# A change to a kernel

A Trainium2 kernel in raw Bass for eight cores. Each change is traced through the code before it is run; then its result is given, and at the end why.

## The inputs

The reference program's inputs, by name, type and shape, before any split over the cores:

~~~text
x: float32 [4, 512, 512]
ctx_2048: float32 [4, 512, 512]
L0_attn_Wq: float32 [512, 512]
L0_attn_bq: float32 [512]
L0_attn_Wk: float32 [512, 512]
L0_attn_bk: float32 [512]
L0_attn_Wv: float32 [512, 512]
L0_attn_bv: float32 [512]
L0_attn_Wo: float32 [512, 512]
L0_attn_bo: float32 [512]
L0_ffn_gate_w: float32 [2816, 512]
L0_ffn_down_w: float32 [512, 1408]
L0_ffn_gate_norm_w: float32 [512]
L0_ffn_down_norm_w: float32 [1408]
L1_attn_W_qkv: float32 [512, 6144]
L1_attn_conv_w: float32 [6144, 1, 4]
L1_attn_W_z: float32 [512, 2048]
L1_attn_W_b: float32 [512, 16]
L1_attn_W_a: float32 [512, 16]
L1_attn_dt_bias: float32 [16]
L1_attn_A_log: float32 [16]
L1_attn_norm_weight: float32 [128]
L1_attn_W_out: float32 [2048, 512]
L1_xattn_Wh: float32 [4, 128, 128]
L1_xattn_wg_w: float32 [512, 512]
L1_xattn_wo_w: float32 [512, 512]
L1_xattn_gn_gamma: float32 [512]
L1_xattn_gn_beta: float32 [512]
L1_ffn_Wc: float32 [1024, 512]
L1_ffn_temperature: float32 []
L1_ffn_genes: float32 [1024, 64]
L1_ffn_Wd: float32 [512, 64]
L1_ffn_Wu: float32 [512, 64]
L1_ffn_norm_w: float32 [512]
L1_ffn_scale: float32 []
~~~

## The kernel

This version passes the check below. Parts that the changes do not touch are left out, as marked.

~~~python
from contextlib import ExitStack
import numpy as np
import concourse.bass as bass
from concourse import mybir
F32 = mybir.dt.float32
BF16 = mybir.dt.bfloat16
ALU = mybir.AluOpType
ACT = mybir.ActivationFunctionType
AX = mybir.AxisListType
P = 128
CORES = 8
B, SEQ, D = 4, 512, 512
OWN = SEQ // CORES
# ... lines 14 to 16 left out
TILES = B * TPB
ROUND = 1.5 * 2.0 ** 23
FIRST_LEVEL = 5
(C_IDENT, C_AFTER, C_UPTO, C_NOTYET, C_HEADS, C_ONES) = range(6)
# ... lines 21 to 23 left out
class Steps:
    def __init__(self, sem, names):
        self.sem, self.names, self.last = sem, list(names), -1
        assert len(set(self.names)) == len(self.names)
    def start(self):
        return self.sem, len(self.names)
    def step(self, name):
        self.last = (self.last + 1) % len(self.names)
        assert self.names[self.last] == name, (self.names[self.last], name)
        return self.sem, 1
    def now(self, i, name):
        return self.sem, max(i * len(self.names) + len(self.names) + self.names.index(name) + 1, 1)
    def before(self, i, name):
        return self.now(i - 1, name)
def each(name, n):
    return [f"{name}{i}" for i in range(n)]
def wide(ap, n):
    return ap.unsqueeze(2).to_broadcast([ap.shape[0], ap.shape[1], n])
def linear_attention(nc, A, x_tok, squares, columns, psum):
    FIRST_BANK = 6
    with ExitStack() as ctx:
        def sb(name, shape, dt=F32):
            return ctx.enter_context(nc.sbuf_tensor("la_" + name, shape, dt))
# ... lines 47 to 50 left out
        x_t = [sb(f"x_t{d}", [P, KT, SEQ]) for d in range(2)]
        q_t, q_relu = sb("q_t", [P, KT, SEQ]), sb("q_relu", [P, KT, SEQ])
        k_lin, k_tok, v_tok = sb("k_lin", [P, TPB, D]), sb("k_tok", [P, TPB, D]), sb("v_tok", [P, TPB, KT, P + 1])
# ... lines 54 to 58 left out
        def sem(name):
            return ctx.enter_context(nc.semaphore("la_" + name))
        rows_in, x_t_in = sem("rows_in"), [sem(f"x_t_in{d}") for d in range(2)]
# ... lines 62 to 75 left out
        def _(sp):
# ... lines 77 to 89 left out
        def _(pe):
# ... lines 91 to 156 left out
        def _(act):
# ... lines 158 to 194 left out
        def _(pool):
# ... lines 196 to 211 left out
        def _(dve):
# ... lines 213 to 255 left out
def fetch_ternary(engine, A, raw, raw_in):
    for n in range(raw.shape[1]):
        src = A["gate_t"][n * P:(n + 1) * P, :] if n < KT else A["down_pieces"][n - KT]
        engine.dma_start(raw[:, n, :], src).then_inc(raw_in[n], 16)
def cross_attention(nc, A, x_tok, squares, columns, psum, raw, raw_in, w_tern, w_mean, inv_rms):
    G = P // 64
    with ExitStack() as ctx:
        def sb(name, shape, dt=F32):
            return ctx.enter_context(nc.sbuf_tensor("xa_" + name, shape, dt))
# ... lines 265 to 270 left out
        ident = squares[:, C_IDENT, :]
        groups = [(j, g) for j in range(KT) for g in range(G)]
        def sem(name):
            return ctx.enter_context(nc.semaphore("xa_" + name))
# ... lines 275 to 278 left out
        pe_turn = Steps(sem("pe_turn"), [f"turn{j}{g}" for j, g in groups])
# ... lines 280 to 287 left out
        _, N, WIDTH = w_tern.shape
# ... lines 289 to 298 left out
        def has(t):
            return 0 <= t < TILES
# ... lines 301 to 303 left out
        def _(sp):
# ... lines 305 to 312 left out
        def _(pool):
# ... lines 314 to 320 left out
            def add(t):
                pool.wait_ge(*scaled_did.now(t, "did"))
                pool.wait_ge(*mixed_did.now(t, "did"))
                pool.tensor_tensor(x_tok[:, t, :], x_tok[:, t, :], mixed[:, :], ALU.add).then_inc(*res_did.step("did"))
# ... lines 325 to 331 left out
        def _(pe):
            for e in (scored, pe_turn, pe_mix, pe_tern):
                pe.sem_inc(*e.start())
            def scores(t, j):
# ... lines 336 to 403 left out
        def _(act):
# ... lines 405 to 477 left out
        def _(dve):
# ... lines 479 to 501 left out
                dve.tensor_tensor(mixed[:, :], mix_bank[:, :], spread[:, :], ALU.mult).then_inc(*mixed_did.step("did"))
# ... lines 503 to 577 left out
def ternary_ffn(nc, A, x_tok, squares, columns, psum, w_tern, w_mean, inv_rms):
    INTER = A["down_t"].shape[0]
    IT = INTER // P
    CHUNK = INTER // 4
    S = 2
    with ExitStack() as ctx:
        def sb(name, shape, dt=F32):
            return ctx.enter_context(nc.sbuf_tensor("tf_" + name, shape, dt))
        gate_norm, down_norm = sb("gate_norm", [P, D]), sb("down_norm", [P, INTER])
        ident, live = sb("ident", [P, P], BF16), sb("live", [P, TILES])
        xn, xq = [sb(f"xn{s}", [P, D]) for s in range(S)], [sb(f"xq{s}", [P, D], BF16) for s in range(S)]
        xq_t = [sb(f"xq_t{s}", [P, KT, P], BF16) for s in range(S)]
        tanh = [sb(f"tanh{k}", [P, CHUNK]) for k in range(2)]
# ... lines 591 to 604 left out
        def sem(name):
            return ctx.enter_context(nc.semaphore("tf_" + name))
        norms_in, ident_ready, std_did, rstd_did, shift_did = (sem(n) for n in ("norms_in", "ident_ready", "std_did", "rstd_did", "shift_did"))
        PAIRS = TILES // S
# ... lines 609 to 617 left out
        dve_input, dve_gate, dve_output = (Steps(sem(n), names) for n, names in (
# ... lines 619 to 625 left out
        def has(i):
            return 0 <= i < PAIRS
        @block.sync
        def _(sp):
# ... lines 630 to 633 left out
        def _(pool):
# ... lines 635 to 662 left out
        def _(pe):
# ... lines 664 to 724 left out
        def _(act):
# ... lines 726 to 812 left out
        def _(dve):
# ... lines 814 to 863 left out
            def sums(i, s):
# ... lines 865 to 908 left out
            for t in range(DVE_TILES):
                dve.tensor_scalar(x_tok[:, t, :], x_tok[:, t, :], all_moments[:, t, 0:1], rstd[:, t:t + 1],
                                  ALU.subtract, ALU.mult)
def delta_attention(nc, A, x_tok, x_own, squares, columns, psum, later):
    H, C, S, TAPS, HP = 16, TPB, 2, 4, P // 2
    PAIRS = H * B // S
    Q, K, V, Z = range(4)
    HALO = OWN + TAPS - 1
    Z0 = 2 ** FIRST_LEVEL
    NB = P // Z0
# ... lines 919 to 924 stand in the diff
        x_t = outer.enter_context(nc.sbuf_tensor("da_x_t", [P, KT, B, SEQ], F32))
        sum_q = outer.enter_context(nc.sbuf_tensor("da_sum_q", [P, OWN_TILES, H], F32))
# ... lines 927 to 931 left out
        w_out = x_t[:, :, :, :].rearrange("p c b n -> p (c b) n")
        with ExitStack() as ctx:
            def sb(name, shape, dt=F32):
                return ctx.enter_context(nc.sbuf_tensor("da_" + name, shape, dt))
            def sem(name):
                return ctx.enter_context(nc.semaphore("da_" + name))
            def two(name, shape, dt=F32):
                return [sb(f"{name}{s}", shape, dt) for s in range(S)]
            ident = squares[:, C_IDENT, :]
            dt_bias, neg_a = sb("dt_bias", [P, H]), sb("neg_a", [P, H])
            taps = sb("taps", [P, H, 3 * TAPS])
# ... lines 943 to 949 stand in the diff
            v_feat, half_tanh = two("v_feat", [P, SEQ]), two("half_tanh", [P, SEQ])
            sums, eps_sums, inv_sums = (sb(n, [P, S, C]) for n in ("sums", "eps_sums", "inv_sums"))
# ... lines 952 to 962 stand in the diff
            outer_product = sb("outer_product", [BLOCKS, Z0 * Z0 // 4])
            p_t = [sb(f"p_t{d}", [P, S, OWN]) for d in range(2)]
            rest, delta, state, rhs = (two(n, [P, P]) for n in ("rest", "delta", "state", "rhs"))
            o_state = sb("o_state", [P, P])
            conv_q, square_q = sb("conv_q", [P, B, OWN]), sb("square_q", [P, B, OWN])
            q_own = [sb(f"q_own{d}", [P, B, OWN]) for d in range(HEADS)]
            z_gate = [sb(f"z_gate{d}", [P, OWN_TILES, P]) for d in range(HEADS)]
            project_bank, turn_bank = psum[0:2], psum[2]
            invert_bank, scan_bank, side_bank = psum[3:5], psum[5:7], psum[7]
            first, second = ([bank[:, n * P:(n + 1) * P] for bank in scan_bank] for n in range(2))
            within, recalled, scores = (side_bank[:, n * P:(n + 1) * P] for n in range(3))
# ... lines 974 to 988 stand in the diff
            pe_out = Steps(sem("pe_out"), ["out"])
            pe_query = Steps(sem("pe_query"), ["q", "z", "norms"])
            act_project = staged("act", "project", ["tap_k", "tanh_k", "tap_v", "tanh_v"])
            act_turn = staged("act", "turn", ["k_tok", "sums", "v_tok"])
            act_root = Steps(sem("act_root"), ["root"])
            act_invert = staged("act", "invert", ["yt5", "yt6"])
            act_side = Steps(sem("act_side"), each("decay", S))
            act_scan = staged("act", "scan", ["rest0", "rest1", "rest2", "delta"])
            act_query = Steps(sem("act_query"), ["tap", "tanh", "square", "tanh_z"])
# ... lines 998 to 1002 left out
            dve_invert = staged("dve", "invert", ["t5", "u5", "u_left", "u_right", "u_decay"])
            dve_scores = Steps(sem("dve_scores"), ["p_t"])
# ... lines 1005 to 1012 stand in the diff
            grams_out, u_in = ([sem(f"{n}{d}") for d in range(2)] for n in ("grams_out", "u_in"))
            block = ctx.enter_context(nc.Block())
            def blocks(ap):
                return ap.rearrange("p (c n) -> p c n", n=P)
# ... lines 1017 to 1019 left out
            def has(i):
                return 0 <= i < PAIRS
            def at(i, s):
                return i // 2, i % 2 * 2 + s
            def chunks_of(i, s, ap):
                h, b = at(i, s)
                return ap[:, b * C:(b + 1) * C, h]
            def chunk_of(i, s, c, ap):
                h, b = at(i, s)
                return ap[:, b * C + c, h:h + 1]
            def own_rows(s):
                return slice(s * OWN, (s + 1) * OWN)
            def keys(i, s, c):
# ... lines 1033 to 1038 stand in the diff
                return scales[:, i % SCALES, s, which, c:c + 1]
            @block.sync
            def _(sp):
                sp.dma_start(w_ba, A["w_ba"].rearrange("(c p) n -> p c n", p=P)).then_inc(once_in, 16)
                sp.dma_start(dt_bias[:, :], A["dt_bias"].partition_broadcast(P)).then_inc(once_in, 16)
                sp.dma_start(neg_a[:, :], A["a_log"].partition_broadcast(P)).then_inc(once_in, 16)
                sp.dma_start(taps[:, :, :], A["conv"].rearrange("p (h k) -> p h k", h=H)).then_inc(once_in, 16)
                sp.dma_start(norm_col[:, :], A["norm_col"]).then_inc(once_in, 16)
                for b in range(B):
                    sp.dma_start(x_own[own_rows(b % S), b // S, :], x_tok[P - OWN:P, b * C + C - 1, :]).then_inc(own_in, 16)
                def weights_of(h):
                    if h >= 2:
                        sp.wait_ge(*pe_project[1].now(2 * (h - 2) + 1, "v"))
# ... lines 1052 to 1057 stand in the diff
                def grams_of(i):
                    for s in range(S):
                        sp.wait_ge(*dve_turn[s].now(i, "n_t"))
# ... lines 1061 to 1078 left out
                def inverse_of(i):
                    for s in range(S):
                        sp.wait_ge(*pe_scan[s].now(i - 2, "w3"))
                    if i < 2:
                        sp.wait_ge(*pool_pre.now(0, f"zero{i}"))
                    for n in range(NB):
                        sp.dma_start(diagonal(u_both[i % 2], n), inverses[i % 2, n].rearrange("q r n -> r q n")).then_inc(u_in[i % 2], 16)
                for h in range(2):
                    weights_of(h)
                sp.wait_ge(*act_pre.now(0, "decay"))
# ... lines 1089 to 1100 stand in the diff
                        blocks_of(it // 2)
                    if it % 2 == 1 and has(it - 2):
                        inverse_of(it - 2)
                sp.wait_ge(*pe_project[1].now(PAIRS - 1, "v"))
                sp.wait_ge(*pe_query.now(H - 1, "z"))
# ... lines 1106 to 1112 stand in the diff
                    if n >= 8:
                        pe.wait_ge(*(dve_pre if n % 2 else act_pre).now(0, f"x_t{n - 8}"))
                    for j in range(C):
                        mm = pe.transpose(psum[n % 8][:, j * P:(j + 1) * P], x_tok[:, b * C + j, c * P:(c + 1) * P], ident)
                    mm.then_inc(*pe_pre.step(f"x_t{n}"))
                pe.wait_ge(*act_pre.now(0, f"x_t{TILES - 2}"))
                pe.wait_ge(*dve_pre.now(0, f"x_t{TILES - 1}"))
                def gates_and_decays():
# ... lines 1121 to 1127 left out
                    for c in range(C):
                        mm = pe.transpose(psum[7][:, c * P:(c + 1) * P], ba_rows[:, c * P:(c + 1) * P], ident)
                    mm.then_inc(*pe_pre.step("turn_ba"))
                def decay_sums():
                    pe.wait_ge(*dve_pre.now(0, "g_log"))
                    for out, which in ((psum[4][:, 0:TILES * H], C_UPTO), (psum[4][:, TILES * H:2 * TILES * H], C_AFTER),
                                       (psum[5][:, 0:TILES * H], C_ONES)):
# ... lines 1135 to 1141 stand in the diff
                        if c == 0 and n == 0:
                            pe.wait_ge(w_in[h % 2], 16 * (h // 2 + 1))
                            pe.wait_ge(*dve_project[s].now(i - 1, "tap_v3"))
                            if s == 0:
                                pe.wait_ge(*(dve_query.now(i // 2, "tap3") if i % 2 else dve_query.now(i // 2 - 1, "z_gate")))
# ... lines 1147 to 1163 left out
                def turn_v(i, s):
                    pe.wait_ge(*dve_project[s].now(i, "silu_v"))
                    pe.wait_ge(*(act_turn[0].now(i, "v_tok") if s else dve_turn[1].now(i, "n_t")))
                    for c in range(C):
                        mm = pe.transpose(turn_bank[:, c * P:(c + 1) * P], v_feat[s][:, c * P:(c + 1) * P], ident)
                    mm.then_inc(*pe_turn[s].step("v"))
                def norms(h):
                    pe.wait_ge(*act_query.now(h, "square"))
                    for t in range(OWN_TILES):
# ... lines 1173 to 1191 stand in the diff
                        pe.wait_ge(*dve_turned.now(i, "t"))
                        pe.wait_ge(*dve_invert[s].now(i - 1, "u_decay"))
                    else:
                        pe.wait_ge(*dve_invert[s].now(i, "u5"))
                    for left, right in pairs_of(l):
                        for c in range(C):
                            mm = pe.matmul(out[right, c * z:(c + 1) * z], n_t(i, s)[left, c, right], t_[left, s, c, 0:z],
                                           start=True, stop=True)
                    mm.then_inc(*pe_invert[s].step(f"yt{l}"))
                def off_both(i, s, l):
# ... lines 1202 to 1204 left out
                    if l == 5:
                        _, right = pairs_of(l)[0]
                        for c in range(C):
                            pe.matmul(out[right, (C + c) * z:(C + c + 1) * z], u[right, c, right], y[s][right, c, :],
                                      start=True, stop=True)
                    for left, right in pairs_of(l):
                        for c in range(C):
                            mm = pe.matmul(out[left, C * HP + c * z:C * HP + (c + 1) * z], y[s][right, c, :],
# ... lines 1213 to 1219 stand in the diff
                        mm = pe.matmul(scores[:, own_rows(s)], keys(i, s, C - 1), q_own[h % HEADS][:, b, :], start=True, stop=True)
                    mm.then_inc(*pe_scores.step("qk"))
                def weigh(i, s, c):
                    if c:
                        pe.wait_ge(*dve_scan[s].now(i, f"rhs{c}"))
                    else:
                        pe.wait_ge(*dve_invert[s].now(i, "u_decay"))
                        pe.wait_ge(*act_turn[s].now(i, "v_tok"))
                        pe.wait_ge(*act_scan[s].now(i - 1, "delta"))
                    pe.matmul(second[s], inverse(i, s)[:, c, :], rhs[s][:, :] if c else v_tok[i % VALUES][:, s, 0, :],
                              start=True, stop=True).then_inc(*pe_scan[s].step(f"w{c}"))
                def grow(i, s, c):
                    pe.wait_ge(*act_scan[s].now(i, f"rest{c}"))
                    pe.matmul(first[s], k_tok[i % TOKENS][:, s, c, :], rest[s][:, :], start=True, stop=True) \
                        .then_inc(*pe_scan[s].step(f"grow{c}"))
                def recall(i, s, c):
                    pe.wait_ge(*dve_scan[s].now(i, f"state{c - 1}"))
# ... lines 1237 to 1245 stand in the diff
                        pe.matmul(within[own_rows(s), :], p_t[i % 2][:, s, :], delta[s][:, :], start=True, stop=True)
                        mm = pe.matmul(recalled[own_rows(s), :], q_own[h % HEADS][:, b, :], state[s][:, :], start=True, stop=True)
                    mm.then_inc(*pe_out.step("out"))
# ... lines 1249 to 1263 left out
                for it in range(PAIRS + SOLVED + 1):
# ... lines 1265 to 1272 left out
                    if it == SOLVED:
                        pe.wait_ge(own_in, 32 * B)
                    products(0, 0, 0, 1)
                    scan(r, weigh, 0)
                    products(0, 0, 2, 3)
# ... lines 1278 to 1292 stand in the diff
                    products(0, 1, 0, 1)
                    scan(r, recall, 2)
# ... lines 1295 to 1299 left out
                    scan(r, grow, 2)
                    scan(n, off_both, 5)
# ... lines 1302 to 1309 stand in the diff
                        gram(a, 1)
                    scan(n, off_left, 6)
                    if has(a):
                        if a % 2 == 0:
                            own_queries(a // 2)
                        else:
# ... lines 1316 to 1321 stand in the diff
                        norms(a // 2)
                    if has(n):
                        queries(n)
                    if has(a):
                        turn_v(a, 0)
            @block.scalar
# ... lines 1328 to 1335 stand in the diff
                def gates_and_decays():
                    act.wait_ge(once_in, 80)
                    act.activation(neg_a[:, :], neg_a[:, :], ACT.Exp).then_inc(*act_pre.step("neg_a"))
                    act.wait_ge(*pe_pre.now(0, "ba"))
                    act.activation(ba_rows, psum[6][:, :], ACT.Copy).then_inc(*act_pre.step("ba_rows"))
                    act.wait_ge(*pe_pre.now(0, "turn_ba"))
                    act.activation(gains[:, 0, :, :].rearrange("p (b c) h -> p b c h", b=B),
                                   psum[7][:, :].rearrange("p (c b n) -> p b c n", c=C, b=B)[:, :, :, 0:H],
                                   ACT.Tanh, scale=0.5).then_inc(*act_pre.step("tanh"))
                    act.wait_ge(*dve_pre.now(0, "g_in"))
                    act.activation(g_abs[:, :, :], g_in[:, :, :], ACT.Abs).then_inc(*act_pre.step("abs"))
                    act.wait_ge(*act_pre.now(0, "abs"))
                    act.activation(g_exp[:, :, :], g_abs[:, :, :], ACT.Exp, scale=-1.0).then_inc(*act_pre.step("exp"))
                    act.wait_ge(*act_pre.now(0, "exp"))
                    act.activation(g_abs[:, :, :], g_exp[:, :, :], ACT.Ln, bias=columns[:, V_ONE:V_ONE + 1]) \
# ... lines 1351 to 1360 stand in the diff
                    if n == 0:
                        act.wait_ge(*pe_scan[s].now(i - KEYS, "state_k3"))
                    else:
                        act.wait_ge(*pe_turn[s].now(i - 1, "v"))
                    act.activation(v_feat[s][:, :] if n else k_feat[i % KEYS][:, s, :], project_bank[s][:, :], ACT.Copy,
                                   scale=taps[:, h, (K + n) * TAPS + 3:(K + n) * TAPS + 4]).then_inc(*act_project[s].step(f"tap_{name}"))
                def tanh(i, s, n, name):
# ... lines 1368 to 1390 left out
                def turned_v(i, s):
                    act.wait_ge(*pe_turn[s].now(i, "v"))
                    act.wait_ge(*dve_scan[s].now(i - VALUES, "rhs3"))
                    act.wait_ge(*act_root.now(i, "root"))
                    for c in range(C):
                        did = act.activation(v_tok[i % VALUES][:, s, c, :], turn_bank[:, c * P:(c + 1) * P], ACT.Copy,
# ... lines 1397 to 1405 stand in the diff
                    for left, right in pairs_of(l):
                        did = act.activation(y[right, :, :], invert_bank[s][right, 0:C * z].rearrange("p (c n) -> p c n", n=z),
                                             ACT.Copy, scale=-1.0)
                    did.then_inc(*act_invert[s].step(f"yt{l}"))
                def weighted(i, s, c):
                    act.wait_ge(*pe_scan[s].now(i, f"w{c}"))
# ... lines 1412 to 1502 left out
                squared_output(PAIRS - 2)
                squared_output(PAIRS - 1)
            @block.gpsimd
            def _(pool):
                for e in (pool_pre, pool_solve, pool_output, pool_decay):
                    pool.sem_inc(*e.start())
# ... lines 1509 to 1520 stand in the diff
                    pool.memset(blocks_inv[:, :, :], 0.0).then_inc(*pool_solve.step("clear"))
                    pool.wait_ge(*pool_solve.now(h, "clear"))
# ... lines 1523 to 1552 left out
            def _(dve):
# ... lines 1554 to 1560 left out
                    dve.tensor_scalar(neg_a[:, :], neg_a[:, :], -1.0, None, ALU.mult).then_inc(*dve_pre.step("neg_a"))
# ... lines 1562 to 1583 left out
                def conv_taps(i, s, n, name):
                    h, _ = at(i, s)
# ... lines 1586 to 1600 left out
                    dve.tensor_copy(sum_q[:, :, h], norm_sums).then_inc(*dve_query.step("norms"))
# ... lines 1602 to 1629 left out
                def new(s, rows, at, z):
                    return invert_bank[s][rows, at:at + C * z].rearrange("p (c n) -> p c n", n=z)
                def double5(i, s):
                    z = Z0
                    dve.wait_ge(*pe_invert[s].now(i, "uu5"))
                    left, right = pairs_of(5)[0]
                    dve.tensor_copy(t_[right, s, :, left], new(s, right, C * z, z)).then_inc(*dve_invert[s].step("t5"))
                    for left, right in pairs_of(5):
                        did = dve.tensor_copy(inverse(i, s)[left, :, right], new(s, left, C * HP, z))
                    did.then_inc(*dve_invert[s].step("u5"))
                def decayed_left(i, s):
# ... lines 1641 to 1654 stand in the diff
                    dve.wait_ge(*pe_out.now(i - 2, "out"))
# ... lines 1656 to 1662 stand in the diff
                        dve.wait_ge(*(act_query.now(h, "tap") if k == 1 else dve_query.now(h, f"tap{k - 1}")))
                        dve.scalar_tensor_tensor(conv_q[:, :, :], query_bank[:, 0:B * HALO].rearrange("p (b n) -> p b n", b=B)
                                                 [:, :, 3 - k:HALO - k], taps[:, h, Q * TAPS + 3 - k:Q * TAPS + 4 - k],
                                                 conv_q[:, :, :], ALU.mult, ALU.add).then_inc(*dve_query.step(f"tap{k}"))
                def silu_q(h):
                    dve.wait_ge(*act_query.now(h, "tanh"))
# ... lines 1669 to 1740 left out
def delta_outputs(nc, A, x_own, gated, sum_o, sum_q, norm_col, w_out, w_out_in, squares, columns, psum, held):
    H, T = gated.shape[2], OWN_TILES
    with ExitStack() as ctx:
        def sb(name, shape, dt=F32):
            return ctx.enter_context(nc.sbuf_tensor("do_" + name, shape, dt))
        def sem(name):
            return ctx.enter_context(nc.semaphore("do_" + name))
# ... lines 1748 to 1758 left out
        def _(sp):
            held.fetch(sp, A)
        @block.tensor
        def _(pe):
# ... lines 1763 to 1777 left out
        def _(act):
# ... lines 1779 to 1794 left out
        def _(dve):
# ... lines 1796 to 1825 left out
class RetentionTables:
    def __init__(self, nc, ctx, A):
        def sb(name, shape):
            return ctx.enter_context(nc.sbuf_tensor("rt_" + name, shape, F32, side="right"))
# ... lines 1830 to 1835 left out
        def sem(name):
            return ctx.enter_context(nc.semaphore("rt_" + name))
# ... lines 1838 to 1840 left out
        for dst, src in ((self.w_h, A["wh"]), (self.w_h_t, A["wh_t"])):
# ... lines 1842 to 1849 left out
        for dst, src in ((self.w_gate, A["wg"]), (self.w_o, A["wo2"])):
            engine.dma_start(dst[:, :, :], src.rearrange("(c p) n -> p c n", p=P)).then_inc(self.rest_in, 16)
        for dst, src in ((self.gamma, A["gn_gamma"]), (self.beta, A["gn_beta"])):
            engine.dma_start(dst[:, :], src.partition_broadcast(P)).then_inc(self.rest_in, 16)
def retention(nc, A, x_own, squares, columns, psum, held, tables, inv_rms):
    H, T, S = D // P, OWN_TILES, B // OWN_TILES
    w_h, w_h_t, mask, ctx_t, ctx_tok = held.w_h, held.w_h_t, held.mask, held.ctx_t, held.ctx_tok
    w_gate, w_o, gamma, beta = held.w_gate, held.w_o, held.gamma, held.beta
    with ExitStack() as ctx:
        def sb(name, shape, dt=F32):
            return ctx.enter_context(nc.sbuf_tensor("rt_" + name, shape, dt))
        def sem(name):
            return ctx.enter_context(nc.semaphore("rt_" + name))
        x_t, q_t, q_back = sb("x_t", [P, KT, T * P]), sb("q_t", [P, H, T * P]), sb("q_back", [P, H, T * P])
# ... lines 1864 to 1867 left out
        ident = squares[:, C_IDENT, :]
        pe_x, act_x, dve_x = Steps(sem("pe_x"), each("turn", T)), Steps(sem("act_x"), ["turn0"]), Steps(sem("dve_x"), ["turn1"])
        pe_q, act_q, dve_q = Steps(sem("pe_q"), ["q0", "q1", "back0", "back1"]), Steps(sem("act_q"), ["q0", "back0"]), Steps(sem("dve_q"), ["q1", "back1"])
        pe_score, pe_mix, pe_out = (Steps(sem(n), ["did"]) for n in ("pe_score", "pe_mix", "pe_out"))
# ... lines 1872 to 1880 left out
        def _(sp):
            tables.fetch(sp, A)
        @block.tensor
        def _(pe):
# ... lines 1885 to 1903 left out
            def scores(h):
# ... lines 1905 to 1959 left out
        def _(act):
# ... lines 1961 to 1995 left out
        def _(dve):
# ... lines 1997 to 2044 left out
class GeneTables:
    def __init__(self, nc, ctx, A):
        def sb(name, shape):
            return ctx.enter_context(nc.sbuf_tensor("gt_" + name, shape, F32))
# ... lines 2049 to 2062 left out
def gene_ffn(nc, A, x_own, squares, columns, psum, tables, inv_rms):
    GENES, GD = A["genes"].shape
    ROUNDS, S = 4, OWN_TILES
    MARK = -3.0e38
    with ExitStack() as ctx:
        def sb(name, shape, dt=F32):
            return ctx.enter_context(nc.sbuf_tensor("gf_" + name, shape, dt))
        def sem(name):
            return ctx.enter_context(nc.semaphore("gf_" + name))
        def two(name, shape):
            return [sb(f"{name}{s}", shape) for s in range(S)]
        w_c, genes, w_down, w_up, norm, scalars = (tables.w_c, tables.genes, tables.w_down, tables.w_up, tables.norm, tables.scalars)
        w_c_in, weights_in, genes_in = tables.w_c_in, tables.weights_in, tables.genes_in
        xn, x_t = two("xn", [P, D]), two("x_t", [P, KT, P])
        logits, left, top = two("logits", [P, GENES]), two("left", [P, GENES]), two("top", [P, ROUNDS, 8])
# ... lines 2078 to 2082 left out
        ident = squares[:, C_IDENT, :]
# ... lines 2084 to 2099 left out
        def _(sp):
# ... lines 2101 to 2106 left out
        def _(pe):
# ... lines 2108 to 2147 left out
        def _(act):
# ... lines 2149 to 2181 left out
        def _(dve):
# ... lines 2183 to 2250 left out
def decoder(nc, A):
    with ExitStack() as ctx:
        def sb(name, shape, scope=ctx):
            return scope.enter_context(nc.sbuf_tensor(name, shape, F32))
        squares, columns = sb("squares", [P, N_SQUARES, P]), sb("columns", [P, N_COLUMNS])
        x_own = sb("x_own", [P, OWN_TILES, D])
        psum = [ctx.enter_context(nc.psum_tensor(f"bank{i}", [P, 512], F32)) for i in range(8)]
        with ExitStack() as whole:
            x_tok = sb("x_tok", [P, TILES, D], whole)
            linear_attention(nc, A, x_tok, squares, columns, psum)
            with ExitStack() as fetched:
                pieces, width = KT + 2, A["gate_t"].shape[1]
                w_tern = fetched.enter_context(nc.sbuf_tensor("w_tern", [P, pieces, width], BF16))
# ... lines 2264 to 2273 left out
def constants():
    i = np.arange(P)
    row, col = i[:, None], i[None, :]
    squares = np.zeros((P, N_SQUARES, P), np.float32)
# ... lines 2278 to 2288 left out
def by_core(core):
    order = window(core)
    decay = np.exp(-np.arange(SEQ, dtype=np.float32) / np.float32(SEQ)).astype(np.float32)[order]
# ... lines 2292 to 2300 left out
def window(core):
    end = (core + 1) * OWN
# ... lines 2303 to 2305 left out
    A = {k: nc.dram_tensor(k + "_dram", a.shape, mybir.dt.from_np(a.dtype), kind="ExternalInput").ap()
         for k, a in arrays.items()}
# ... lines 2308 to 2310 left out
def kernel(**inputs):
# ... lines 2312 to 2316 left out
    for core in range(CORES):
        own = {**by_core(core), **lay_out_window(inputs["x"], inputs["ctx_2048"], core)}
# ... lines 2319 to 2322 left out
def lay_out_window(x, ctx, core):
    end = (core + 1) * OWN
# ... lines 2325 to 2354 left out
~~~

## The check

Each version is built for the chip and then run in the instruction-level simulator with its race detector on. The run must end, and the outputs must be finite and agree with the reference within bounds. A version can fail by a data race, a semaphore race, a deadlock, NaN or inf, wrong values, a read of memory that it has not written, or a refusal by the build. The simulator fills memory that was never written with NaN and refuses most reads of bytes that still belong to an earlier tile.

## Change 1, to the kernel above

~~~diff
--- before.py
+++ after.py
@@ -919,6 +919,7 @@
     BLOCKS = S * NB * S * C
     grams = nc.dram_tensor("da_grams", (S, NB, S * C, Z0, Z0), F32, kind="Internal").ap()
     inverses = nc.dram_tensor("da_inverses", (S, NB, S * C, Z0, Z0), F32, kind="Internal").ap()
+    sums_dram = nc.dram_tensor("da_decay_sums", (TILES, H, P), F32, kind="Internal").ap()
     KEYS, TOKENS, VALUES, GRAMS, SCALES, HEADS = 5, 5, 4, 4, 8, 3
     SOLVED = 3
     with ExitStack() as outer:
@@ -943,7 +944,8 @@
             gains = sb("gains", [P, 2, TILES, H])
             g_log, neg_decay, decay_end = (sb(n, [P, TILES, H]) for n in ("g_log", "neg_decay", "decay_end"))
             own_decay = sb("own_decay", [P, OWN_TILES, H])
-            ident_b, notyet_b = sb("ident_b", [P, P], BF16), sb("notyet_b", [P, P], BF16)
+            cum = sb("cum", [P, TILES, H])
+            limit = sb("limit", [P, P])
             weights = two("weights", [P, KT, 4, P])
             k_feat = [sb(f"k_feat{d}", [P, S, SEQ]) for d in range(KEYS)]
             k_tok, v_tok = ([sb(f"{n}{d}", [P, S, C, P]) for d in range(deep)] for n, deep in (("k_tok", TOKENS), ("v_tok", VALUES)))
@@ -952,11 +954,12 @@
             root = [sb(f"root{d}", [P, S, C]) for d in range(2)]
             scales = sb("scales", [P, SCALES, S, 2, C])
             squared, squared_o = sb("squared", [P, C, P]), sb("squared_o", [P, P])
-            gm, d_t = two("gm", [P, C, P]), two("d_t", [P, C, P])
+            diff = [sb(f"diff{d}", [P, S, C, P]) for d in range(2)]
             t_, y32, y64 = sb("t", [P, S, C, HP]), two("y32", [P, C, Z0]), two("y64", [P, C, HP])
             u_both = [sb(f"u{d}", [P, S, C, P]) for d in range(2)]
             g_in, g_abs, g_exp, decay = (k_tok[3][:, n // 2, n % 2 * 2:n % 2 * 2 + 2, :].rearrange("p c n -> p (c n)")
                                          .rearrange("p (c h) -> p c h", h=H) for n in range(4))
+            cum_rows = k_tok[4][:, 0, 0:2, :]
             w_ba = v_tok[3][:, 0, 0, :].rearrange("p (c n) -> p c n", c=KT)
             ba_rows = v_tok[3][:, 1, :, :].rearrange("p c n -> p (c n)")
             blocks_in, blocks_inv = (sb(n, [BLOCKS, Z0, Z0]) for n in ("blocks_in", "blocks_inv"))
@@ -974,15 +977,14 @@
             norm_sums = side_bank[:, 3 * P:3 * P + OWN_TILES]
             query_bank = project_bank[0]
             once_in, w_in = sem("once_in"), [sem(f"w_in{d}") for d in range(2)]
-            pe_pre = Steps(sem("pe_pre"), each("x_t", TILES) + ["ba", "turn_ba", "sums"])
-            act_pre = Steps(sem("act_pre"), ["ident_b", "notyet_b"] + each("x_t", TILES)[0::2] + ["neg_a", "ba_rows", "tanh", "abs", "exp", "log", "decay", "to_end", "end"])
+            pe_pre = Steps(sem("pe_pre"), each("x_t", TILES) + ["ba", "turn_ba", "sums", "turn_cum"])
+            act_pre = Steps(sem("act_pre"), each("x_t", TILES)[0::2] + ["neg_a", "ba_rows", "tanh", "abs", "exp", "log", "decay", "cum", "to_end", "end", "cum_rows"])
             dve_pre = Steps(sem("dve_pre"), each("x_t", TILES)[1::2] + ["own", "neg_a", "g_in", "beta", "g_sum", "g_log", "neg_decay", "beta_rest"])
-            own_in = sem("own_in")
+            own_in, rows_in = sem("own_in"), sem("rows_in")
             def staged(engine, stage, names):
                 return [Steps(sem(f"{engine}_{stage}{s}"), names) for s in range(S)]
             pe_project, pe_turn = staged("pe", "project", ["k", "v"]), staged("pe", "turn", ["k", "gram", "v"])
             pe_invert = staged("pe", "invert", ["yt5", "uu5", "yt6", "uu6"])
-            pe_side = Steps(sem("pe_side"), each("decay", S))
             pe_scores = Steps(sem("pe_scores"), ["qk"])
             pe_scan = staged("pe", "scan", ["w0", "grow0", "state_k1", "w1", "grow1", "state_k2", "w2", "grow2",
                                             "state_k3", "w3"])
@@ -1005,8 +1007,8 @@
             dve_output = Steps(sem("dve_output"), ["o"])
             dve_scan = staged("dve", "scan", ["state0", "rhs1", "state1", "rhs2", "state2", "rhs3"])
             dve_query = Steps(sem("dve_query"), ["tap1", "tap2", "tap3", "silu", "z_gate", "norms"])
-            pool_decay = Steps(sem("pool_decay"), each("gm", S))
-            pool_pre = Steps(sem("pool_pre"), ["zero0", "zero1", "zero_t"])
+            pool_decay = Steps(sem("pool_decay"), each("diff", S))
+            pool_pre = Steps(sem("pool_pre"), ["zero0", "zero1", "zero_t", "limit"])
             pool_output = Steps(sem("pool_output"), ["gated"])
             pool_solve = Steps(sem("pool_solve"), ["clear", "eye"] + [f"{n}{j}" for j in range(Z0 - 1, 0, -1) for n in ("outer", "row")])
             blocks_in_did, inverses_out = sem("blocks_in_did"), sem("inverses_out")
@@ -1033,6 +1035,8 @@
                 return k_feat[i % KEYS][:, s, c * P:(c + 1) * P]
             def inverse(i, s):
                 return u_both[i % 2][:, s]
+            def d_t(i, s):
+                return diff[i % 2][:, s]
             def n_t(i, s):
                 return n_both[i % GRAMS][:, s]
             def gain(i, s, c, which):
@@ -1052,6 +1056,12 @@
                         sp.wait_ge(*pe_query.now(h - 2, "z"))
                     sp.dma_start(weights[h % 2][:, :, :, :].rearrange("p c j n -> p (c j n)"), A["qkvz"][h]) \
                         .then_inc(w_in[h % 2], 16)
+                def rows_of(i):
+                    h, b = at(i, 0)
+                    sp.wait_ge(*dve_scores.now(i - 2, "p_t"))
+                    sp.wait_ge(rows_in, 32 + 16 * i)
+                    sp.dma_start(diff[i % 2][:, :, :, :].rearrange("p s c n -> p (s c) n"),
+                                 sums_dram[b * C:(b + S) * C, h, :].partition_broadcast(P)).then_inc(rows_in, 16)
                 def diagonal(ap, n):
                     some = slice(n * Z0, (n + 1) * Z0)
                     return ap[some, :, :, some].rearrange("p s c n -> p (s c) n")
@@ -1089,12 +1099,18 @@
                 for b in range(B):
                     sp.dma_start(own_decay[own_rows(b % S), b // S, :], decay[P - OWN:P, b * C + C - 1, :]) \
                         .then_inc(own_in, 16)
+                sp.wait_ge(*act_pre.now(0, "cum_rows"))
+                for n in range(2):
+                    sp.dma_start(sums_dram[n * TILES // 2:(n + 1) * TILES // 2, :, :].rearrange("t h p -> (t h) p"), cum_rows[:, n, :]) \
+                        .then_inc(rows_in, 16)
                 for it in range(PAIRS + 2):
                     if it % 2 == 0 and 2 <= it // 2 + 1 < H:
                         weights_of(it // 2 + 1)
                     if it % 2 == 1 and has(it - 3):
                         inverses_of(it // 2 - 1)
                         inverse_of(it - 3)
+                    if has(it - 2):
+                        rows_of(it - 2)
                     if has(it):
                         grams_of(it)
                     if it % 2 == 1 and has(it):
@@ -1106,7 +1122,7 @@
                 sp.dma_start(w_out, A["w_out"].rearrange("(h p) n -> p h n", p=P)).then_inc(w_out_in, 16)
             @block.tensor
             def _(pe):
-                for e in (pe_pre, *pe_project, *pe_turn, *pe_invert, pe_side, pe_scores, *pe_scan, pe_out, pe_query):
+                for e in (pe_pre, *pe_project, *pe_turn, *pe_invert, pe_scores, *pe_scan, pe_out, pe_query):
                     pe.sem_inc(*e.start())
                 for n in range(TILES):
                     b, c = divmod(n, KT)
@@ -1135,7 +1151,12 @@
                         mm = pe.matmul(out, squares[:, which, :], g_log[:, :, :].rearrange("p c h -> p (c h)"),
                                        start=True, stop=True)
                     mm.then_inc(*pe_pre.step("sums"))
-                pe.wait_ge(*act_pre.now(0, "notyet_b"))
+                def turn_sums():
+                    pe.wait_ge(*act_pre.now(0, "end"))
+                    for n in range(2):
+                        mm = pe.transpose(psum[5][:, n * P:(n + 1) * P],
+                                          cum[:, n * TILES // 2:(n + 1) * TILES // 2, :].rearrange("p c h -> p (c h)"), ident)
+                    mm.then_inc(*pe_pre.step("turn_cum"))
                 def project(i, s, n, steps):
                     h, b = at(i, s)
                     for c in steps:
@@ -1173,19 +1194,6 @@
                         mm = pe.matmul(norm_sums[:, t:t + 1], square_q[:, t * S:(t + 1) * S, :].rearrange("p b n -> p (b n)"),
                                        squares[:, C_ONES, 0:1], start=True, stop=True)
                     mm.then_inc(*pe_query.step("norms"))
-                def decays(i, s):
-                    pe.wait_ge(*pool_decay.now(i, f"gm{s}"))
-                    if s:
-                        pe.wait_ge(*act_side.now(i, "decay0"))
-                    else:
-                        pe.wait_ge(*act_side.now(i - 1, "decay1"))
-                        pe.wait_ge(*dve_output.now(i - 2, "o"))
-                        pe.wait_ge(*dve_scores.now(i - 1, "p_t"))
-                        pe.wait_ge(*dve_query.now(min((i + SOLVED) // 2, H) - 1, "norms"))
-                    pe.matmul(side_bank[:, :], squares[:, C_AFTER, :], gm[s][:, :, :].rearrange("p c n -> p (c n)"),
-                              start=True, stop=False)
-                    pe.matmul(side_bank[:, C * P - OWN:C * P], ident_b[:, :], notyet_b[:, P - OWN:P], start=False, stop=True) \
-                        .then_inc(*pe_side.step(f"decay{s}"))
                 def off_left(i, s, l):
                     out, z = invert_bank[s], 2 ** l
                     if l == 5:
@@ -1213,7 +1221,6 @@
                                            u[right, c, right], start=True, stop=True)
                     mm.then_inc(*pe_invert[s].step(f"uu{l}"))
                 def queries(i):
-                    pe.wait_ge(*act_side.now(i, "decay1"))
                     pe.wait_ge(*dve_query.now(i // 2, "silu"))
                     for s in range(S):
                         h, b = at(i, s)
@@ -1237,9 +1244,7 @@
                     pe.matmul(first[s], keys(i, s, c), state[s][:, :], start=True, stop=True) \
                         .then_inc(*pe_scan[s].step(f"state_k{c}"))
                 def outputs(i):
-                    pe.wait_ge(*act_side.now(min(i + 1, PAIRS - 1), "decay1"))
                     pe.wait_ge(*dve_scores.now(i, "p_t"))
-                    pe.wait_ge(*dve_output.now(i - 1, "o"))
                     for s in range(S):
                         h, b = at(i, s)
                         pe.wait_ge(*act_scan[s].now(i, "delta"))
@@ -1278,15 +1283,14 @@
                     scan(r, grow, 0)
                     if it == 0:
                         decay_sums()
-                        pe.wait_ge(*act_pre.now(0, "end"))
+                        turn_sums()
+                        pe.wait_ge(*act_pre.now(0, "cum_rows"))
                     products(1, 0, 0, 1)
                     scan(r, recall, 1)
                     products(1, 0, 2, 3)
                     scan(r, weigh, 1)
                     if has(a - 1):
                         turn_v(a - 1, 1)
-                    if has(n):
-                        decays(n, 0)
                     scan(r, grow, 1)
                     if has(a):
                         turn_k(a, 0)
@@ -1302,8 +1306,6 @@
                     if has(a):
                         turn_k(a, 1)
                     scan(r, recall, 3)
-                    if has(n):
-                        decays(n, 1)
                     products(1, 1, 0, 1)
                     scan(r, weigh, 3)
                     if has(a):
@@ -1316,6 +1318,9 @@
                             own_gates(a // 2)
                     scan(n, off_both, 6)
                     products(1, 1, 2, 3)
+                    pe.wait_ge(*dve_output.now(r - 1, "o"))
+                    pe.wait_ge(*dve_scores.now(min(n, PAIRS) - 1, "p_t"))
+                    pe.wait_ge(*dve_query.now(min(it // 2, H) - 1, "norms"))
                     if has(r):
                         outputs(r)
                     if has(a) and a % 2 == 1:
@@ -1328,8 +1333,6 @@
             def _(act):
                 for e in (act_pre, *act_project, *act_turn, act_root, *act_invert, act_side, *act_scan, act_query, act_output, act_squared):
                     act.sem_inc(*e.start())
-                act.activation(ident_b[:, :], squares[:, C_IDENT, :], ACT.Copy).then_inc(*act_pre.step("ident_b"))
-                act.activation(notyet_b[:, :], squares[:, C_NOTYET, :], ACT.Copy).then_inc(*act_pre.step("notyet_b"))
                 for n in range(0, TILES, 2):
                     act.wait_ge(*pe_pre.now(0, f"x_t{n}"))
                     act.activation(x_t[:, n % KT, n // KT, :], psum[n % 8][:, :], ACT.Copy).then_inc(*act_pre.step(f"x_t{n}"))
@@ -1351,10 +1354,13 @@
                         .then_inc(*act_pre.step("log"))
                 def decay_sums():
                     act.wait_ge(*pe_pre.now(0, "sums"))
-                    for dst, src, name in ((decay[:, :, :], psum[4][:, 0:TILES * H], "decay"),
-                                           (gains[:, 1, :, :], psum[4][:, TILES * H:2 * TILES * H], "to_end"),
-                                           (decay_end[:, :, :], psum[5][:, 0:TILES * H], "end")):
-                        act.activation(dst.rearrange("p c h -> p (c h)"), src, ACT.Exp).then_inc(*act_pre.step(name))
+                    for dst, src, func, name in ((decay[:, :, :], psum[4][:, 0:TILES * H], ACT.Exp, "decay"),
+                                                 (cum[:, :, :], psum[4][:, 0:TILES * H], ACT.Copy, "cum"),
+                                                 (gains[:, 1, :, :], psum[4][:, TILES * H:2 * TILES * H], ACT.Exp, "to_end"),
+                                                 (decay_end[:, :, :], psum[5][:, 0:TILES * H], ACT.Exp, "end")):
+                        act.activation(dst.rearrange("p c h -> p (c h)"), src, func).then_inc(*act_pre.step(name))
+                    act.wait_ge(*pe_pre.now(0, "turn_cum"))
+                    act.activation(cum_rows[:, :, :].rearrange("p n t -> p (n t)"), psum[5][:, 0:2 * P], ACT.Copy).then_inc(*act_pre.step("cum_rows"))
                 def tap(i, s, n, name):
                     h, _ = at(i, s)
                     act.wait_ge(*pe_project[s].now(i, name))
@@ -1397,9 +1403,8 @@
                                              scale=root[i % 2][:, s, c:c + 1])
                     did.then_inc(*act_turn[s].step("v_tok"))
                 def expo(i, s):
-                    act.wait_ge(*pe_side.now(i, f"decay{s}"))
-                    act.wait_ge(*dve_scores.now(i - 1, "p_t"))
-                    act.activation(d_t[s][:, :, :], blocks(side_bank[:, :]), ACT.Exp).then_inc(*act_side.step(f"decay{s}"))
+                    act.wait_ge(*pool_decay.now(i, f"diff{s}"))
+                    act.activation(d_t(i, s), d_t(i, s), ACT.Exp).then_inc(*act_side.step(f"decay{s}"))
                 def off_left(i, s, l):
                     act.wait_ge(*pe_invert[s].now(i, f"yt{l}"))
                     z, y = 2 ** l, (y32 if l == 5 else y64)[s]
@@ -1509,12 +1514,19 @@
                 for d in range(2):
                     pool.memset(u_both[d][:, :, :, :], 0.0).then_inc(*pool_pre.step(f"zero{d}"))
                 pool.memset(t_[:, :, :, :], 0.0).then_inc(*pool_pre.step("zero_t"))
+                pool.memset(limit[:, 0:P - OWN], 0.0)
+                pool.tensor_copy(limit[:, P - OWN:P], squares[:, C_NOTYET, P - OWN:P]).then_inc(*pool_pre.step("limit"))
                 pool.wait_ge(*dve_pre.now(0, "g_log"))
                 def decays(i):
+                    h, _ = at(i, 0)
+                    pool.wait_ge(rows_in, 32 + 16 * (i + 1))
+                    pool.wait_ge(*pool_pre.now(0, "limit"))
                     for s in range(S):
-                        pool.wait_ge(*pe_side.now(i - 1, f"decay{s}"))
-                        pool.tensor_tensor(gm[s][:, :, :], squares[:, C_UPTO, :].unsqueeze(1).to_broadcast([P, C, P]),
-                                           wide(chunks_of(i, s, g_log), P), ALU.mult).then_inc(*pool_decay.step(f"gm{s}"))
+                        for c in range(C - 1):
+                            pool.tensor_scalar(diff[i % 2][:, s, c, :], diff[i % 2][:, s, c, :], chunk_of(i, s, c, cum), 0.0,
+                                               ALU.subtract, ALU.min)
+                        pool.scalar_tensor_tensor(diff[i % 2][:, s, C - 1, :], diff[i % 2][:, s, C - 1, :], chunk_of(i, s, C - 1, cum),
+                                                  limit[:, :], ALU.subtract, ALU.min).then_inc(*pool_decay.step(f"diff{s}"))
                 def solve(h):
                     if h:
                         pool.wait_ge(inverses_out, 16 * h)
@@ -1641,14 +1653,14 @@
                     u = inverse(i, s)
                     dve.wait_ge(*dve_invert[s].now(i, "u5"))
                     dve.wait_ge(*act_side.now(i, f"decay{s}"))
-                    dve.tensor_tensor(u[:, :, 0:HP], u[:, :, 0:HP], d_t[s][:, :, 0:HP], ALU.mult).then_inc(*dve_invert[s].step("u_left"))
+                    dve.tensor_tensor(u[:, :, 0:HP], u[:, :, 0:HP], d_t(i, s)[:, :, 0:HP], ALU.mult).then_inc(*dve_invert[s].step("u_left"))
                 def double6(i, s):
                     u = inverse(i, s)
                     dve.wait_ge(*pe_invert[s].now(i, "uu6"))
                     left, right = pairs_of(6)[0]
-                    dve.tensor_tensor(u[right, :, right], u[right, :, right], d_t[s][right, :, right], ALU.mult) \
+                    dve.tensor_tensor(u[right, :, right], u[right, :, right], d_t(i, s)[right, :, right], ALU.mult) \
                         .then_inc(*dve_invert[s].step("u_right"))
-                    dve.tensor_tensor(u[left, :, right], new(s, left, C * HP, HP), d_t[s][left, :, right], ALU.mult) \
+                    dve.tensor_tensor(u[left, :, right], new(s, left, C * HP, HP), d_t(i, s)[left, :, right], ALU.mult) \
                         .then_inc(*dve_invert[s].step("u_decay"))
                 def end_invert(i):
                     dve.wait_ge(*pe_scores.now(i, "qk"))
@@ -1656,7 +1668,7 @@
                     dve.wait_ge(*act_output.now(i - 1, "o_state"))
                     dve.wait_ge(*act_side.now(i, "decay1"))
                     for s in range(S):
-                        did = dve.tensor_tensor(p_t[i % 2][:, s, :], scores[:, own_rows(s)], d_t[s][:, C - 1, P - OWN:P], ALU.mult)
+                        did = dve.tensor_tensor(p_t[i % 2][:, s, :], scores[:, own_rows(s)], d_t(i, s)[:, C - 1, P - OWN:P], ALU.mult)
                     did.then_inc(*dve_scores.step("p_t"))
                 def taps_q(h):
                     for k in (1, 2, 3):
~~~

### Trace

1. Hunks in order.
- New DRAM tensor `sums_dram` (16, 16, 128).
- `ident_b` and `notyet_b` leave; `cum` [P,16,16] and `limit` [P,P] enter.
- `gm` and `d_t` leave; `diff`, two of [P,S,C,P], enters. `cum_rows` is a view of `k_tok[4]`.
- `pe_pre` gains `turn_cum`. `act_pre` loses two names and gains `cum` and `cum_rows`. `rows_in` enters and `pe_side` leaves.
- `pool_decay` is renamed and `pool_pre` gains `limit`. The helper `d_t(i, s)` is added.
- SP gains `rows_of`, two stores of `cum_rows`, and the call `rows_of(it - 2)`.
- PE gains `turn_sums` and loses `decays`; waits leave `queries` and `outputs`, and three waits enter before `outputs(r)`.
- ACT copies `cum` and `cum_rows`; `expo` works in place.
- Pool builds `limit` and computes differences. DVE reads `d_t(i, s)`.

2. Names and counts. ACT emits `decay`, `cum`, `to_end`, `end`, then `cum_rows`, exactly the order of the list. PE emits `sums` and then `turn_cum`. Pool emits `zero0`, `zero1`, `zero_t`, `limit`. The assertion in `step` holds for all of them. One semaphore leaves and one enters.

3. Space per partition. Removed: 512 B of bf16, 4096 of `gm`, 4096 of `d_t`, together 8704. Added: 1024 + 512 + 8192 = 9728. The growth is 1 KiB; the whole total cannot be formed from the printed lines.

4. Setup on PE and ACT. `turn_sums` waits for `act_pre` "end", so ACT has finished reading `psum[5]` and has written `cum`. Two transposes go to columns 0:128 and 128:256; each input is `cum[:, 8n:8n+8, :]`, 128 columns wide. ACT waits for `turn_cum` and copies 256 columns. PE waits for `cum_rows` before going on. Is there a cycle? ACT reaches `turn_cum` only after "end", and PE needs only "end" first. No cycle, and no two engines are in bank 5 together.

5. Layout through DRAM. Store n writes tiles 8n..8n+7 as rows (t h), 128 rows of 128, from `cum_rows[:, n, :]`, whose partition is (c h). These agree. The load for i=0 has h=0, b=0 and takes tiles 0:8; i=1 takes 8:16; i=31 has h=15 and takes 8:16. The source is [8,128] broadcast over 128 partitions, and the destination `p (s c) n` is [128,8,128]. Tile b*C + s*C + c matches `chunk_of`, which uses (b+s)*C+c.

6. `rows_in`. The two stores bring 32. `rows_of(0)` waits for 32, so both stores have landed before the read of DRAM. `rows_of(1)` waits for 48, and `rows_of(31)` for 528. Pool waits for 48 at i=0 and 544 at i=31. Can an increment of a later load satisfy an earlier wait? Load i+1 is issued only after SP has seen the full count of load i, so the loads are never in flight together.

7. Reuse of `diff`. Load i=2 overwrites `diff[0]` after `dve_scores.now(0, "p_t")`. Readers of pair 0 are `u_left`, `u_right`, `u_decay` and `p_t`, all on DVE, whose queue the Trainium skill's PSUM page calls strict FIFO. `queries(0)` follows the inverse work on PE, and `p_t` also waits for `act_side` "decay1", which covers ACT's in-place Exp. ACT waited for Pool's `diff{s}`. The chain from old readers and writers to the new DMA is complete. DVE's call order is left out, but the old `expo` overwrote `d_t` behind the same `p_t` increment.

8. Does `k_tok[4]` get overwritten while SP still reads `cum_rows`? Its tokens are written for pair 4, after `turn_k(4, 0)` on PE. With r=0 in that trip, `weigh(0, s, 0)` stands before it and waits for `u_decay` of pair 0; that needs `decay{s}`, Pool's diff, and `rows_in` ≥ 48. The stores have finished by then.

9. Arithmetic. The old product gave the sum of g over k after m and up to n: cum[n]-cum[m] for n>m and zero otherwise. The new one is row cum[n] minus pointer cum[m], then min 0. With g not positive, n<m gives a nonnegative difference clipped to 0, and the diagonal is exactly 0 because the row is a transposed copy. In the last chunk, `limit` is 0 on columns 0:64 and NOTYET on 64:128. Where NOTYET is 0 the min is the same clip; where it is strongly negative Exp gives 0, as the added penalty did. Its constants are left out, but the old addition needs that form. Cancellation stays within one 128-token chunk in fp32, so the error is small.

10. Pool operands. All are SBUF and fp32, with a [P,1] pointer scalar. `memset(limit[:, 0:P - OWN])` has no increment; does the wait on "limit" cover it? Each Q7 core runs its share in order on its own 16 partitions, and `tensor_copy` completes only when all eight cores have finished, so the memset is done too. The same reasoning covers the three `tensor_scalar` calls before the incrementing one. `cum` is visible through `cum_rows`, SP and `rows_in`. Whether Pool accepts `scalar_tensor_tensor` the Trainium skill does not say, so a refusal there stays possible.

11. Bank 7 after the removed `decays`. The old waits at n were o(n-2), p_t(n-1) and norms((n+3)//2-1). With n=it-3 and r=n-1, inferred from `range(PAIRS + SOLVED + 1)`, the new waits are o(r-1)=o(n-2), p_t(n-1) and norms(it//2-1): the same values, now before `outputs`, `norms` and `queries`, the remaining PE writes to that bank.
- it=0: all indices are negative and are met by the start count.
- it=5: o(0), p_t(1), norms(1). `norms(2)` follows in this trip, so its predecessor is covered.
- it=35: o(30), p_t(31), norms(15).
ACT's read of `recalled` for pair r-1=n-2 is covered because `p_t(n-1)` waits for its step `o_state`. The order of ACT and DVE reads after `queries` lies in unchanged left-out lines. ACT's `expo` no longer touches the bank, so dropping the `act_side` waits opens nothing there.

12. Does SP close a cycle? At trip `it` it waits for p_t(it-4), which needs PE's trip it-1, and only then issues `grams_of(it)`, which needs trip `it`. PE at trip `it` needs rows(it-3), issued at SP trip it-1. At odd trips `inverses_of` needs Pool's solve(it//2-1).
For Pool, decays(2h) needs SP trip 2h+2, reachable after `blocks_of(h)` without solve(h). decays(2h+1) needs trip 2h+3, which needs solve(h). The old decays(2h+1) waited for `pe_side` "decay1" of pair 2h, behind `off_left`, and that also needed solve(h). Conversely, `blocks_of(h)` needs p_t(2h-3), hence decays(2h-3); the old PE order needed gm(2h-2) before it. Any Pool order that worked before still works. The last trip, it=33, issues rows_of(31), so all 32 pairs are served.

13. DVE operands. `u` and `d_t(i, s)` start at the same partitions in `u_left`, `u_right` and `u_decay`, so no instruction takes two SBUF inputs from different quadrants. `p_t` has one PSUM input and one SBUF input.

14. Weighing. No certain fault was found. The riskiest new access is the DMA into `diff[i % 2]`, closed by `sp.wait_ge(*dve_scores.now(i - 2, "p_t"))` together with the `rows_in` count. Left over are the legality of the Pool instruction, the unseen space total, and the unseen loop orders on ACT and Pool. The forecast is a pass.

Verdict before the run: it passes the check (chance of passing: 80 in 100).

### Result

The version was refused by the build.

~~~text
ValueError: I-17356: Engine Pool is invalid for TensorScalarPtr instruction. Must be DVE. A scalar_tensor_tensor runs only on the Vector engine (DVE), and the compiler refuses the program. Use nc.vector.scalar_tensor_tensor
  line 2282, in decoder: held = delta_attention(nc, A, x_tok, x_own, squares, columns, psum, ctx)
  line 1510, in delta_attention: @block.gpsimd
  line 1557, in _: decays(2 * h)
  line 1528, in decays: pool.scalar_tensor_tensor(diff[i % 2][:, s, C - 1, :], diff[i % 2][:, s, C - 1, :], chunk_of(i, s, C - 1, cum),
~~~

## Trying a fix

Step 10 left open whether Pool accepts `scalar_tensor_tensor`; I-17356, raised at line 1528 from line 1557, says only DVE does. The three preceding `tensor_scalar` calls were accepted. The last chunk needs subtract and clip, then `limit` added by `tensor_tensor`, with a semaphore step between, since the second reads the first.

~~~diff
--- before.py
+++ after.py
@@ -1008,5 +1008,5 @@
             dve_scan = staged("dve", "scan", ["state0", "rhs1", "state1", "rhs2", "state2", "rhs3"])
             dve_query = Steps(sem("dve_query"), ["tap1", "tap2", "tap3", "silu", "z_gate", "norms"])
-            pool_decay = Steps(sem("pool_decay"), each("diff", S))
+            pool_decay = Steps(sem("pool_decay"), [f"{n}{s}" for s in range(S) for n in ("less", "diff")])
             pool_pre = Steps(sem("pool_pre"), ["zero0", "zero1", "zero_t", "limit"])
             pool_output = Steps(sem("pool_output"), ["gated"])
@@ -1523,9 +1523,11 @@
                     pool.wait_ge(*pool_pre.now(0, "limit"))
                     for s in range(S):
-                        for c in range(C - 1):
-                            pool.tensor_scalar(diff[i % 2][:, s, c, :], diff[i % 2][:, s, c, :], chunk_of(i, s, c, cum), 0.0,
-                                               ALU.subtract, ALU.min)
-                        pool.scalar_tensor_tensor(diff[i % 2][:, s, C - 1, :], diff[i % 2][:, s, C - 1, :], chunk_of(i, s, C - 1, cum),
-                                                  limit[:, :], ALU.subtract, ALU.min).then_inc(*pool_decay.step(f"diff{s}"))
+                        for c in range(C):
+                            did = pool.tensor_scalar(diff[i % 2][:, s, c, :], diff[i % 2][:, s, c, :], chunk_of(i, s, c, cum), 0.0,
+                                                     ALU.subtract, ALU.min)
+                        did.then_inc(*pool_decay.step(f"less{s}"))
+                        pool.wait_ge(*pool_decay.now(i, f"less{s}"))
+                        pool.tensor_tensor(diff[i % 2][:, s, C - 1, :], diff[i % 2][:, s, C - 1, :], limit[:, :],
+                                           ALU.add).then_inc(*pool_decay.step(f"diff{s}"))
                 def solve(h):
                     if h:
~~~

Pool now issues only forms already accepted here: `tensor_scalar`, and `tensor_tensor` with add as in cross attention. The clip leaves 0 where the mask is likely negative, so adding `limit` matches the min. `pool_decay` emits less0, diff0, less1, diff1 in list order, and waits by name stay right. No space is added. A second fault in the unrun schedule, or in the left-out loop orders, remains the main risk; a pass is likelier. Chance of passing: 77 in 100.

The patched version passed the check.

The pass confirms that Pool takes `tensor_scalar` followed by `tensor_tensor`, and that the schedule and values hold in the simulator; the patched version was not run on a chip. The patch cures the fault for the check. It gives up the fused call for one more instruction and a wait per `s`. Whether that wait is needed the run does not show: both instructions start at partition 0, so each Q7 core reads back only what it wrote itself. That the mask is negative was a guess at left-out constants. The add could cover only columns `P - OWN:P`, where `limit` holds the mask.

## Why change 1 failed

The deciding rule is the builder's and comes from its message: a `scalar_tensor_tensor` runs on DVE alone. Before the change Pool's `decays` used `tensor_tensor` with ALU.mult, and PE added the mask through `ident_b` and `notyet_b`, so no such call stood on Pool. The refusal comes while the program is built, so no schedule or value plays a part.

On a chip. The build refuses this version, so no program exists and nothing reaches a chip.

The trace in hindsight. Step 10 found the right instruction but did not settle it: "a refusal there stays possible." Step 14 then counted this among residual risks, named the DMA into `diff[i % 2]` as the riskiest access, and gave 80 for a pass. Dtype, memory space and scalar shape had been checked; that the operation exists on Pool had not.

The printed code offered a warning short of proof. The one printed `scalar_tensor_tensor` of the kernel before the change is `dve.scalar_tensor_tensor(conv_q...`, while printed Pool compute there is `memset` and `tensor_tensor`. The missing precedent decides nothing by itself: `tensor_scalar` on Pool had none in the printed code either, and it passed. Knowledge of the builder's engine rule decides it.

The recounted totals of step 3, 8704 and 9728 bytes, hold, as do the `rows_in` values 48, 528 and 544 in step 6. The trace named no second fault, and the patched version showed none.

To carry over. When a change moves arithmetic to another engine, check each operation name against that engine before tracing order or values: here `scalar_tensor_tensor` is refused on Pool, while `tensor_scalar` and `tensor_tensor` are accepted there.
